# A change to a kernel

A Trainium2 kernel in raw Bass. Each change is traced through the code before it is run; then its result is given, and at the end why.

## The inputs

From the reference program:

~~~python
kernel_name = 'mk_flamingo_gated_d1_seqx_r4_3f2243'
~~~

The reference program's inputs, by name, type and shape:

~~~text
x: float32 [8, 112, 512]
ctx_2048: float32 [8, 375, 512]
g_xattn: float32 [1]
g_ffn: float32 [1]
L0_xattn_ln_w: float32 [512]
L0_xattn_ln_b: float32 [512]
L0_xattn_wq: float32 [2048, 512]
L0_xattn_wq_scale: float32 []
L0_xattn_q_in_scale: float32 [512]
L0_xattn_wqx: float32 [2048, 512]
L0_xattn_wqx_scale: float32 []
L0_xattn_qx_in_scale: float32 [512]
L0_xattn_wk: float32 [1024, 512]
L0_xattn_wk_scale: float32 []
L0_xattn_k_in_scale: float32 [512]
L0_xattn_wv: float32 [1024, 512]
L0_xattn_wv_scale: float32 []
L0_xattn_v_in_scale: float32 [512]
L0_xattn_w_kv_x: float32 [2048, 512]
L0_xattn_qln_w: float32 [128]
L0_xattn_qln_b: float32 [128]
L0_xattn_kln_w: float32 [128]
L0_xattn_kln_b: float32 [128]
L0_xattn_qxln_w: float32 [128]
L0_xattn_qxln_b: float32 [128]
L0_xattn_kxln_w: float32 [128]
L0_xattn_kxln_b: float32 [128]
L0_xattn_wproj: float32 [512, 4096]
L0_xattn_proj_w_scale: float32 []
L0_xattn_proj_in_scale: float32 []
L0_xattn_proj_smooth: float32 [4096]
L0_ffn_Wr: float32 [512, 8]
L0_ffn_Wg: float32 [8, 512, 512]
L0_ffn_Wu: float32 [8, 512, 512]
L0_ffn_Wd: float32 [8, 512, 512]
~~~

## The kernel

This version passes the check below. Parts that the changes do not touch are left out, as marked.

~~~python
from contextlib import ExitStack
import concourse.bass as bass
from concourse import mybir
F32 = mybir.dt.float32
F32R = mybir.dt.float32r
BF16 = mybir.dt.bfloat16
U16 = mybir.dt.uint16
U32 = mybir.dt.uint32
ALU = mybir.AluOpType
ACT = mybir.ActivationFunctionType
AX = mybir.AxisListType.X
P = 128
B, T, D = 8, 112, 512
TC, NC = 375, 3
CT = TC // NC
KB = D // P
NH, G, HD = 16, 8, 128
HPG = NH // G
GP = 4
HP = NH // GP
NT = B * T
EX, FF = 8, 512
FB = FF // P
HALF = NT // 2
TJ = NT // P
GROUP = ((0, 4), (4, TJ))
TI = 2 * TJ + EX - 1
# ... lines 28 to 31 left out
CQ, CQX, CK, CKX, CVX, CV = 0, 512, 1024, 1280, 1536, 1792
WC = 2048
USED = ((CQ, CQX), (CQX, CK), (CK, CKX), (CV, WC), (CKX, CV))
# ... lines 35 to 39 left out
def transformer_block(nc, x, ctxT, vecs, scalars, smooth, w_in, wproj, Wr, Wg, Wu, Wd, out):
    catd = nc.dram_tensor("cat_scratch", (GP * B, P, 8 * T), BF16)
    cat_w = catd.ap() if hasattr(catd, "ap") else catd
    normed = nc.dram_tensor("normed_rows", (NT, D), F32).ap()
    with ExitStack() as top:
# ... lines 45 to 54 left out
        ident = sb(top, "ident", [P, P])
# ... lines 56 to 61 left out
        with ExitStack() as c:
            xq = sb(c, "xq", [P, 4, KB, NT], BF16)
# ... lines 64 to 67 left out
            attention(nc, c, sb, ps, sem, x, vecs, scalars, smooth, ctxT, wproj, cat_w, vec, scal, gate,
                      proj_scale, ident, mhalf, epst, xq, smi, weights, shared, wp_load, cat_load, results)
        with ExitStack() as c:
            projected_experts(nc, c, sb, ps, sem, x, wproj, cat_w, (Wg, Wu, Wd), Wr, ident, mhalf, proj_scale,
                              gate, shared, wp_load, cat_load, results, normed, out)
class CentredWeights:
# ... lines 74 to 84 left out
    def means(self, v, g, k):
        mean = self.mean[:, bass.ds(k, 1), :].rearrange("p a b -> p (a b)")
# ... lines 87 to 89 left out
        v.tensor_reduce(mean, self.raw[:, bass.ds(k, 1), 0:LNC].rearrange("p a (h d) -> p (a h) d", d=HD),
                        AX, ALU.add).then_inc(self.sum, 1)
        v.wait_ge(self.sum, 4 * g + k + 1)
        v.tensor_tensor(mean, mean, self.wmul[:, bass.ds(k, 1), :].rearrange("p a b -> p (a b)"),
                        ALU.mult).then_inc(self.mu, 1)
    def centre(self, act, g, k, part):
# ... lines 96 to 98 left out
        block_k = bass.ds(k, 1)
        for h in range(4 * part, 4 * part + 4):
            cols = self.raw[:, block_k, h * HD:(h + 1) * HD].rearrange("p a b -> p (a b)")
            mean = self.mean[:, block_k, h:h + 1].rearrange("p a b -> p (a b)")
            if h < CKX // HD:
                n = 0 if h < CQX // HD else 1 if h < CK // HD else 2
                act.activation(cols, cols, ACT.Identity, bias=mean, scale=self.wsc[:, n, block_k])
            else:
                act.activation(cols, cols, ACT.Identity, bias=mean)
        if part == 2:
            cols = self.raw[:, block_k, CV:WC].rearrange("p a b -> p (a b)")
            act.activation(cols, cols, ACT.Copy, scale=self.wsc[:, 3, block_k]).then_inc(self.cen, 1)
class SplitWeights:
    def __init__(self, c, sb, sem):
        self.raw = [sb(c, f"raw_{n}", [P, KB, FF]) for n in "gud"]
        self.hi = [sb(c, f"hi_{n}", [P, 2 * KB, FF], F32R) for n in "gud"]
        self.lo = [sb(c, f"lo_{n}", [P, 2 * KB, FF], F32R) for n in "gud"]
# ... lines 116 to 122 left out
    def slot(self, half, e, n):
        at = (e + 1) % 2 * KB
        return flat(half[n][:, at:at + KB, :])
    def low(self, v, e, n):
        v.wait_ge(self.h_done[n], e + 1)
        v.tensor_tensor(self.slot(self.lo, e, n), flat(self.raw[n][:, :, :]),
                        self.slot(self.hi, e, n).bitcast(F32), ALU.subtract).then_inc(self.l_done[n], 1)
class Results:
# ... lines 131 to 138 left out
    def exponents(self, v, t):
# ... lines 140 to 146 left out
        v.tensor_scalar(e[:, :].bitcast(U16), e[:, :].bitcast(U16), TINY, UP, ALU.max, ALU.add).then_inc(self.rnd, 1)
    def rounded(self, v, t):
        v.wait_ge(self.rnd, 3 * t + 2)
        y = self.y[t % 2]
        v.tensor_tensor(y[:, :], y[:, :], self.e[:, :], ALU.add).then_inc(self.rnd, 1)
# ... lines 152 to 157 left out
def normed_rows(shared):
    return shared[:, KB * WC - TJ * D:].rearrange("p (j d) -> p j d", j=TJ)
def normed_channels(shared):
    return shared[:, 0:KB * NT].rearrange("p (k n) -> p k n", k=KB)
def flat(ap):
    return ap.rearrange("p a b -> p (a b)")
def cat_tile(shared):
    return shared[:, 4 * D:4 * D + B * 4 * T].bitcast(BF16).rearrange("p (b n) -> p b n", b=B)
# ... lines 166 to 189 left out
def attention(nc, c, sb, ps, sem, x, vecs, scalars, smooth, ctxT, wproj, catd, vec, scal, gate,
              proj_scale, ident, mhalf, epst, xq, smi, weights, shared, wp_load, cat_load, results):
# ... lines 192 to 217 left out
    at = HP * TC
    valx = work[:, at:at + 2 * NC * 256].rearrange("p (a k n) -> p a k n", a=2, k=NC)
    at += 2 * NC * 256
    pcrossT = work[:, at:at + NC * HP * T].rearrange("p (k h t) -> p k h t", k=NC, h=HP)
    xs = work[:, 0:TJ * D].rearrange("p (j d) -> p j d", j=TJ)
# ... lines 223 to 234 left out
    bank = ps(c, "bank", [P, 8, 512])
    p_proj = bank[:, 0:2, :]
    p_tr = bank[:, 2:4, :]
    p_self = bank[:, 4, :]
    p_cross = bank[:, 5:7, :]
    p_out = bank[:, 7, :]
    pt = bank[:, :, :].rearrange("p (k a) n -> p k (a n)", k=KB)
# ... lines 242 to 255 left out
    y_done = sem(c, "y_done")
# ... lines 257 to 300 left out
    def own_columns(eng, k):
        eng.wait_ge(weights.mu, k + 1)
        for n, (lo, hi) in enumerate(USED[:3]):
            heads = w_raw[:, k, lo:hi].rearrange("p (h d) -> p h d", d=HD)
            mean = weights.mean[:, k, lo // HD:hi // HD].unsqueeze(2).to_broadcast([P, (hi - lo) // HD, HD])
            eng.scalar_tensor_tensor(out=heads, in0=heads, scalar=weights.wsc[:, n, k:k + 1], in1=mean,
                                     op0=ALU.mult, op1=ALU.add)
        cols = w_raw[:, k, CV:WC]
        eng.tensor_scalar(cols, cols, weights.wsc[:, 3, k:k + 1], None, ALU.mult).then_inc(w_cen, 1)
    def split_low(eng, n):
        lo, hi = USED[n]
        return eng.tensor_tensor(w_lo[:, :, lo:hi], w_raw[:, :, lo:hi], w_hi[:, :, lo:hi].bitcast(F32), ALU.subtract)
    @block.sync
    def _(sp):
# ... lines 315 to 325 left out
        tokens = x.rearrange("b t d -> (b t) d")
        sp.dma_start(xs[:, 0, :], tokens[0:P, :]).then_inc(x_in[0], 16)
# ... lines 328 to 330 left out
        for j in range(1, TJ):
            sp.dma_start(xs[:, j, :], tokens[j * P:(j + 1) * P, :]).then_inc(x_in[j], 16)
# ... lines 333 to 338 left out
        for gp in range(GP):
# ... lines 340 to 347 left out
            else:
# ... lines 349 to 351 left out
                for n in range(4):
                    sp.dma_start(shared[:, n * D:(n + 1) * D], wproj[0, n]).then_inc(wp_load[n], 16)
# ... lines 354 to 361 left out
    def _(pool):
        pool.sem_inc(cl_done, 3)
        pool.memset(ident[:, :], 0.0).then_inc(pool_self, 1)
# ... lines 365 to 367 left out
        pool.affine_select(out=ident[:, :], in_=ident[:, :], compare_op=ALU.not_equal, fill=1.0,
                           base=0, pattern=[[-1, P]], channel_multiplier=1).then_inc(const_done, 1)
        for j in range(TJ):
            one = slice(j, j + 1)
# ... lines 372 to 377 left out
        def rstd(s, j):
            rows, lo, hi = STAT[j]
# ... lines 380 to 383 left out
            pool.tensor_tensor(va[0:rows, lo:hi], ss[0:rows, lo:hi], epst[0:rows, lo:hi],
                               ALU.add).then_inc(va_done, 1)
# ... lines 386 to 390 left out
            pool.tensor_tensor(rs[0:rows, lo:hi], va[0:rows, lo:hi], mhalf[0:rows, lo:hi],
# ... lines 392 to 421 left out
    def _(act):
# ... lines 423 to 428 left out
        def w_high(g, n, change):
# ... lines 430 to 436 left out
            lo, hi = USED[n]
            act.activation(w_hi[:, :, lo:hi], w_raw[:, :, lo:hi], ACT.Copy).then_inc(wh_done[n], 1)
        def c_high(s, k):
            act.wait_ge(c_in_done[k], 16 * (lin(s) + 1))
            act.wait_ge(pj_rdy, pj_no(before(s), 3 + k))
            act.activation(flat(c_hi[:, k, :, :]), flat(c_raw[:, k, :, :]), ACT.Copy).then_inc(ch_done, 1)
        def squares(s, j, n):
# ... lines 444 to 449 left out
            act.activation(sq[:, j % 2, 0:n], p_proj[:, j % 2, 0:n], ACT.Square,
                           scale=float(HD) ** -0.5).then_inc(pj_done, 1)
        def summed_squares(s, j):
            act.wait_ge(va_done, st_no(before(s), j))
            act.wait_ge(pj_done, pj_no(s, j) - 1)
            rows, lo, hi = STAT[j]
            kept = sqx if j >= 3 else sq[:, j % 2, :]
            for h in range(hi - lo):
                part = slice(h * HD, (h + 1) * HD)
                last = act.activation(kept[0:rows, part], p_proj[0:rows, j % 2, part], ACT.Square,
                                      scale=float(HD) ** -0.5, accum_out=ss[0:rows, lo + h:lo + h + 1])
            last.then_inc(pj_done, 1)
        def take(s, j):
            bank, par = p_proj[:, j % 2, :], s[1] % 2
# ... lines 464 to 468 left out
            if j < 2:
                act.activation((nq, nqx)[j][:, :], bank, ACT.Copy)
                squares(s, j, 512)
            elif j == 2:
                act.wait_ge(ou_rdy, 2 * lin(s))
                own = act.activation(val[0:T, par, :], bank[0:T, 256:512], ACT.Copy)
                if has_tile(s):
                    act.activation(nk[:, :], bank[:, 0:256], ACT.Copy)
# ... lines 477 to 479 left out
            else:
                act.activation(nkx[0:CT, j - 3, :], bank[0:CT, 0:256], ACT.Copy)
                act.activation(valx[0:CT, par, j - 3, :], bank[0:CT, 256:512], ACT.Copy)
                summed_squares(s, j)
        def turned(t, n):
# ... lines 485 to 491 left out
            if n >= 3:
                act.activation(kxT[:, n - 3, :], turn_bank(n)[:, 0:TC], ACT.Identity, bias=b,
                               scale=w).then_inc(t_done, 1)
# ... lines 495 to 499 left out
            act.activation(dst[:, u % 2, :, T - own:T], src[:, :, 0:own], ACT.Identity, bias=b, scale=w)
            act.activation(dst[:, 1 - u % 2, :, 0:P - own], src[:, :, own:P], ACT.Identity, bias=b,
                           scale=w).then_inc(t_done, 1)
# ... lines 503 to 516 left out
        def scaled_inputs(k):
            for n in range(4):
                last = act.activation(xq[:, n, k, :], pt[:, k, 0:NT], ACT.Identity, bias=xof[:, n, k:k + 1],
                                      scale=xsc[:, n, k:k + 1])
            last.then_inc(y_done, 1)
# ... lines 522 to 592 left out
        for j in range(TJ):
            act.wait_ge(rstd_done, j + 1)
            act.activation(xs[:, j, :], xs[:, j, :], ACT.Identity, bias=shift[:, j:j + 1],
                           scale=root[:, j:j + 1]).then_inc(normed, 1)
# ... lines 597 to 599 left out
    def _(pe):
# ... lines 601 to 605 left out
        def of_tokens(out, n, rows, lo, w, g, *blocks):
            if g is not None:
                for block in blocks: pe.wait_ge(wh_done[block], g + 1)
            for i in range(2 * KB):
# ... lines 610 to 612 left out
                m = pe.matmul(out, xqs[:, n, k, 0:rows], (w_hi, w_lo)[i // KB][:, k, lo:lo + w],
                              start=(i == 0), stop=(i == 2 * KB - 1))
            return m
        def project(s, j, g=None):
            pe.wait_ge(pj_done, pj_no(s, j) - (1 if j == 0 and s == (0, 1) else 2))
            bank = p_proj[:, j % 2, :]
            if j == 0 or not has_tile(s):
                pe.wait_ge(xqs_done, lin(s) + 1)
            if s == FIRST and j == 3:
                pe.wait_ge(y_done, 1)
            if j < 2:
                m = of_tokens(bank, j, P, (CQ, CQX)[j], 512, g, j)
            elif j == 2:
                if has_tile(s):
                    of_tokens(bank[:, 0:256], 2, P, CK, 256, g, 2)
                m = of_tokens(bank[0:T, 256:512], 3, T, CV, 256, g, 3)
            else:
# ... lines 630 to 632 left out
                for i in range(3 * KB):
# ... lines 634 to 637 left out
                    m = pe.matmul(bank[0:CT, :], a[:, ch, k, :], w[:, k, CKX:CV],
# ... lines 639 to 651 left out
        def turn(t, n):
            pe.wait_ge(ln_done, st_no(t, (0, 1, 2, 5, 5)[n]))
            bank_free(t, n)
            if n < 3:
                src = (nq, nqx, nk)[n]
                for h in range((4, 4, 2)[n]):
                    m = pe.transpose(turn_bank(n)[:, h * P:(h + 1) * P], src[:, h * P:(h + 1) * P], ident[:, :])
            else:
                for k in range(NC):
                    m = pe.transpose(turn_bank(n)[:, k * CT:(k + 1) * CT],
                                     nkx[0:CT, k, (n - 3) * P:(n - 2) * P], ident[0:CT, 0:CT])
# ... lines 663 to 677 left out
        def turn_self(t):
            pe.wait_ge(ns_done, lin(t) + 2)
            bank_free(t, 5)
            for h in range(HP):
                m = pe.transpose(p_tr[0:T, 0, h * T:(h + 1) * T], pself[0:T, h, :], ident[0:T, 0:T])
            m.then_inc(tr_rdy, 1)
        def turn_cross(t, h):
            pe.wait_ge(nx_done, 4 * (lin(t) + 1) + h + 1)
            bank_free(t, 6 + h)
            for k in range(NC):
                m = pe.transpose(p_tr[0:CT, 1 - h % 2, k * T:(k + 1) * T], pcross[0:T, h, k * CT:(k + 1) * CT],
                                 ident[0:T, 0:T])
# ... lines 690 to 765 left out
        for j in range(TJ):
            pe.wait_ge(normed, j + 1)
            for k in range(KB):
                m = pe.transpose(pt[:, k, j * P:(j + 1) * P], xs[:, j, k * P:(k + 1) * P], ident[:, :])
# ... lines 770 to 772 left out
    def _(v):
# ... lines 774 to 780 left out
        CH = 3
        def smooth_of(g):
            v.wait_ge(ya_done, 2 * B * g + 2)
            v.tensor_copy(smg[:, :], smi[:, bass.ds(g, 1), :].rearrange("p a b -> p (a b)"))
# ... lines 785 to 787 left out
        def w_low_half(g, n, half):
            v.wait_ge(wh_done[n], g + 1)
            (lo, hi), ks = USED[n], slice(2 * half, 2 * half + 2)
            last = v.tensor_tensor(w_lo[:, ks, lo:hi], w_raw[:, ks, lo:hi], w_hi[:, ks, lo:hi].bitcast(F32),
# ... lines 792 to 799 left out
        def statistics(j):
# ... lines 801 to 806 left out
            v.tensor_scalar(mv[:, j, 1:2], mv[:, j, 1:2], 1.0 + EPS, EPS * EPS, ALU.mult,
                            ALU.add).then_inc(stat_done, 1)
# ... lines 809 to 816 left out
        def other_columns():
# ... lines 818 to 820 left out
            link(v.tensor_reduce(mean, heads, AX, ALU.add))
            link(v.tensor_scalar(mean, mean, -1.0 / HD, None, ALU.mult))
            v.tensor_tensor(heads, heads, mean.unsqueeze(3).to_broadcast([P, KB, 2, HD]), ALU.add).then_inc(wx_cen, 1)
        def scales_of_weights():
# ... lines 825 to 829 left out
            for n, (lo, hi) in enumerate(((0, 4), (4, 8), (8, 10))):
                last = v.tensor_scalar(wmul[:, :, lo:hi], wsc[:, n, :].unsqueeze(2).to_broadcast([P, KB, hi - lo]),
# ... lines 832 to 841 left out
        def own_means(k):
            mean = weights.mean[:, k, 0:CKX // HD]
            v.wait_ge(weights.in_done[k], 32)
            v.tensor_reduce(mean, w_raw[:, k, 0:CKX].rearrange("p (h d) -> p h d", d=HD),
                            AX, ALU.add).then_inc(weights.sum, 1)
            v.wait_ge(weights.sum, k + 1)
            v.tensor_tensor(mean, mean, weights.wmul[:, k, 0:CKX // HD], ALU.mult).then_inc(weights.mu, 1)
        def rounding(u, half, first, last):
            y = xq[:, :, 2 * half:2 * half + 2, u * P:(u + 1) * P]
            e = re[:, :, :, :]
            v.wait_ge(y_done, 2 * half + 2)
            for n in range(first, last + 1):
# ... lines 854 to 856 left out
                elif n == 1:
                    ins = v.tensor_scalar(e.bitcast(U16), e.bitcast(U16), TINY, UP, ALU.max, ALU.add)
                else:
                    ins = v.tensor_tensor(y, y, e, (ALU.add, ALU.subtract)[n - 2])
# ... lines 861 to 872 left out
        def sums(s, j):
            rows, lo, hi = STAT[j]
# ... lines 875 to 877 left out
            v.tensor_reduce(ss[0:rows, lo:hi],
                            sq[0:rows, j % 2, 0:(hi - lo) * HD].rearrange("p (h d) -> p h d", d=HD),
                            AX, ALU.add).then_inc(rd_done, 1)
        def scale(s, j):
            rows, lo, hi = STAT[j]
# ... lines 883 to 885 left out
            v.tensor_tensor(buf, buf, rs[0:rows, lo:hi].unsqueeze(2).to_broadcast([rows, hi - lo, HD]),
# ... lines 887 to 928 left out
        def last_step(s, t, g, change):
# ... lines 930 to 942 left out
            scale(s, 3)
# ... lines 944 to 949 left out
            scale(s, 4)
            if change == "keys":
                w_low_half(g, 1, 1)
                smoothed(t, 1)
                scale(s, 5)
                w_low(g, 2)
                w_low(g, 3)
            else:
                scale(s, 5)
                smoothed(t, 1)
        def step(s, t, g, change, k):
# ... lines 961 to 980 left out
            if A: scale(s, 0)
# ... lines 982 to 986 left out
            if A: scale(s, 1)
# ... lines 988 to 991 left out
            if A: scale(s, 2)
            if Q and not A: smoothed(t, 0)
            if A: inputs((s[0], s[1] + 1))
            if A: scale(s, 3)
            if spread: rounding(s[1] + 2, 1, 0, 1)
            if Q: smoothed(t, 1)
            if A: scale(s, 4)
            if change is None and g is not None and s[1] <= KB: weights.means(v, g, s[1] - 1)
            if change == "queries": w_low(g, 0)
            if A: scale(s, 5)
# ... lines 1002 to 1005 left out
            if change == "first":
                w_low(g, 4)
                own_means(3)
                for j in range(KB):
                    own_columns(v, j)
                rounding(0, 0, 0, 3)
                rounding(0, 1, 0, 3)
                inputs(s)
                for n in range(4):
                    w_low(g, n)
                rounding(1, 0, 0, 3)
                rounding(1, 1, 0, 3)
                inputs((s[0], s[1] + 1))
                constants()
                smooth_of(g)
                v.sem_inc(rd_done, 3)
                for j in (3, 4, 5, 0, 1, 2):
                    scale(s, j)
                rounding(2, 0, 0, 3)
                rounding(2, 1, 0, 3)
        for j in range(TJ):
            statistics(j)
        scales_of_inputs()
        scales_of_weights()
        other_columns()
        own_means(0)
        own_means(1)
        own_means(2)
        passes(v, step)
STAT = ((P, 0, 4), (P, 4, 8), (P, 8, 10), (CT, 10, 12), (CT, 12, 14), (CT, 14, 16))
def projected_experts(nc, c, sb, ps, sem, x, wproj, catd, W, Wr, ident, mhalf, proj_scale, gate,
                      shared, w_load, cat_load, results, normed, out):
    NB, LB = 8, 4
    N = 2 * NB
    M = N * GP // 2
    CH = 2 * TJ
    wr = sb(c, "wr", [P, KB, EX])
    x1 = sb(c, "x1", [P, TJ, D])
    ffn = SplitWeights(c, sb, sem)
    hi, lo, l_done = ffn.hi, ffn.lo, ffn.l_done
    w_raw = shared[:, 0:4 * D].rearrange("p (r d) -> p r d", r=4)
    odd = sb(c, "p_cat", [P, B * NB * T], BF16)
    cat = (cat_tile(shared), odd[:, :].rearrange("p (b n) -> p b n", b=B))
    xs = normed_rows(shared)
    xT = normed_channels(shared)
    st = sb(c, "st1", [P, TJ, 6])
    mv = sb(c, "mv1", [P, TJ, 2])
    rstd = sb(c, "rstd1", [P, TJ])
    shift = sb(c, "shift", [P, TJ])
    acc = ps(c, "p_acc", [P, TJ, D])
# ... lines 1056 to 1061 stand in the diff
    pr = sb(c, "pr", [P, TJ, EX])
    m1 = sb(c, "m1", [P, TJ])
    idx = sb(c, "idx", [P, TJ, EX], U32)
    idf = sb(c, "idf", [P, TJ, 2])
    one_hot = sb(c, "one_hot", [P, 2, TJ, EX])
    chosen = sb(c, "chosen", [P, TJ, EX], BF16)
    full = sb(c, "full", [P, EX, TJ])
    n_tiles = sb(c, "n_tiles", [P, EX])
    upto = sb(c, "upto", [P, EX, EX])
    ends = sb(c, "ends", [P, EX + 1])
    of_tile = sb(c, "of_tile", [P, TI])
    tab = sb(c, "tab", [P, TI + EX], U32)
    place = sb(c, "place", [P, TJ, EX])
    picked = sb(c, "picked", [P, 2, TJ, EX])
    slot_f = sb(c, "slot_f", [P, CH])
    slot = sb(c, "slot", [P, CH], U32)
    lane = sb(c, "lane", [P, CH], U32)
    tile = sb(c, "tile", [P, CH], U32)
    lane_f = sb(c, "lane_f", [P, CH], BF16)
    tile_f = sb(c, "tile_f", [P, CH])
    g_rest = sb(c, "g_rest", [P, 3, CH])
    g_part = sb(c, "g_part", [P, 3, CH], BF16)
    blk = sb(c, "blk", [P, 2, TI])
    row = sb(c, "row", [P, TI])
    of_row = sb(c, "of_row", [P, 2, TI], U32)
    gate_of = sb(c, "gate_of", [P, 2, TI])
    expert_no = sb(c, "expert_no", [P, EX])
    tile_no = sb(c, "tile_no", [P, TI])
    lane_no = sb(c, "lane_no", [P, P])
    lane_bf = sb(c, "lane_bf", [P, P], BF16)
    block_row = sb(c, "block_row", [P, TJ])
    block_no = sb(c, "block_no", [P, 2, TJ])
    part_no = sb(c, "part_no", [P, 1])
    le = sb(c, "le", [P, EX, EX])
    tri = sb(c, "tri", [P, P])
    tri_bf = sb(c, "tri_bf", [P, P], BF16)
    ones_bf = sb(c, "ones_bf", [P, P], BF16)
    minus = sb(c, "minus", [P, P], F32R)
    def in_odd(at, n, dt):
        return odd[:, at:at + n] if dt is BF16 else odd[:, at:at + 2 * n].bitcast(dt)
    y = in_odd(0, 2 * D, F32).rearrange("p (r d) -> p r d", r=2)
    lane_hot = in_odd(4 * D, CH * P, BF16).rearrange("p (n l) -> p n l", n=CH)
    at = 4 * D + CH * P
    tile_hot = in_odd(at, CH * TI, F32).rearrange("p (n i) -> p n i", n=CH)
    at += 2 * CH * TI
    where = in_odd(at, CH * 2 * TI, BF16).rearrange("p (n a i) -> p n a i", n=CH, a=2)
    at += CH * 2 * TI
    share = in_odd(at, CH * 3 * TI, BF16).rearrange("p (n a i) -> p n a i", n=CH, a=3)
    at += CH * 3 * TI
    past = in_odd(at, TI * EX, F32).rearrange("p (i e) -> p i e", i=TI)
    xr = shared[:, 0:3 * D].rearrange("p (r d) -> p r d", r=3)
    xh = sb(c, "xh", [P, 2, D], F32R)
    xl = sb(c, "xl", [P, 2, D], F32R)
    sg, up_out, hf = (results.held[:, 2 * k * FF:2 * (k + 1) * FF].bitcast(F32) for k in range(3))
# ... lines 1116 to 1121 stand in the diff
    wr_in = sem(c, "wr_in")
    hi_done = sem(c, "ph_done")
    lo_done = sem(c, "pl_done")
    cr_done = sem(c, "cr_done")
    mm_done = sem(c, "pm_done")
    acc_done = sem(c, "acc_done")
    x1_done = sem(c, "x1_done")
    bn_done = sem(c, "bn_done")
    ag_done = sem(c, "ag_done")
    stat_done = sem(c, "stat_done1")
    rstd_pow = sem(c, "rstd_pow")
    rstd_done = sem(c, "rstd_done1")
    norm_done = sem(c, "norm_done1")
    tr_done = sem(c, "tr_done1")
    xT_done = sem(c, "xT_done")
    lg_rdy = sem(c, "lg_rdy")
    normed_kept = sem(c, "normed_kept")
    out_kept = sem(c, "out_kept")
    const_done = sem(c, "const_done2")
    pool_self = sem(c, "pool_self2")
    top_cen = sem(c, "top_cen")
    ex_done = sem(c, "lg_exp")
    chosen_done = sem(c, "chosen_done")
    rank_rdy = sem(c, "rank_rdy")
    tab_done = sem(c, "tab_done")
    hot_done = sem(c, "hot_done")
    where_rdy = sem(c, "where_rdy")
    row_done = sem(c, "row_done")
    share_done = sem(c, "share_done")
    share_rdy = sem(c, "share_rdy")
    gate_done = sem(c, "gate_done")
    dve = sem(c, "dve_chain2")
    xr_in = [sem(c, f"xr_in{r}") for r in range(3)]
    tx_rdy = sem(c, "tx_rdy")
    xh_done = sem(c, "xh_done")
    sx_rdy = sem(c, "sx_rdy2")
    xl_done = sem(c, "xl_done")
    g_rdy = sem(c, "g_rdy")
    u_rdy = sem(c, "u_rdy")
    sg_done = sem(c, "sg_done")
    up_done = sem(c, "up_done")
    hf_done = sem(c, "hf_done")
    th_rdy = sem(c, "th_rdy")
    hh_done = sem(c, "hh_done")
    sh_rdy = sem(c, "sh_rdy")
    hl_done = sem(c, "hl_done")
    dn_rdy = sem(c, "dn_rdy")
    y_done = sem(c, "y_done2")
    added = sem(c, "added")
    block = c.enter_context(nc.Block())
    tokens = out.rearrange("b t d -> (b t) d")
    @block.sync
    def _(sp):
# ... lines 1175 to 1201 left out
        out_b = tokens.rearrange("(j p) d -> p j d", p=P)
# ... lines 1203 to 1211 left out
    def _(pool):
# ... lines 1213 to 1226 left out
        pool.memset(ones_bf[:, :], 1.0).then_inc(pool_self, 1)
        pool.memset(ends[:, 0:1], 0.0).then_inc(pool_self, 1)
        pool.wait_ge(pool_self, 10)
        pool.affine_select(out=le[:, :, :], in_=le[:, :, :], compare_op=ALU.is_ge, fill=0.0, base=0,
                           pattern=[[1, EX], [-1, EX]], channel_multiplier=0).then_inc(pool_self, 1)
        pool.affine_select(out=tri[:, :], in_=tri[:, :], compare_op=ALU.is_gt, fill=0.0, base=0,
                           pattern=[[1, P]], channel_multiplier=-1).then_inc(pool_self, 1)
        pool.memset(block_row[:, 0:1], -1.0).then_inc(const_done, 1)
        pool.wait_ge(pool_self, 12)
        pool.tensor_scalar(minus[:, :], ident[:, :], -1.0, None, ALU.mult).then_inc(const_done, 1)
        pool.tensor_copy(tri_bf[:, :], tri[:, :]).then_inc(const_done, 1)
        pool.tensor_copy(lane_bf[:, :], lane_no[:, :]).then_inc(const_done, 1)
        for j in range(TJ):
            one = slice(j, j + 1)
            pool.wait_ge(stat_done, j + 1)
            pool.tensor_tensor(rstd[:, one], mv[:, j, 1:2], mhalf[:, 0:1], ALU.pow).then_inc(rstd_pow, 1)
            pool.wait_ge(rstd_pow, j + 1)
            pool.tensor_tensor(shift[:, one], mv[:, j, 0:1], rstd[:, one], ALU.mult).then_inc(rstd_done, 1)
        def gather(i):
            if i >= 3:
                pool.wait_ge(tx_rdy, i - 2)
            pool.indirect_dma_start(
                out=xr[:, i % 3, :], out_offset=None, in_=normed[:, :],
                in_offset=bass.IndirectOffsetOnAxis(ap=of_row[:, 0, i:i + 1], axis=0)).then_inc(xr_in[i % 3], 16)
        def product(i):
            pool.wait_ge(sg_done, i + 1)
            pool.wait_ge(up_done, i + 1)
            if i >= 1:
                pool.wait_ge(th_rdy, i)
            pool.tensor_tensor(hf[:, :], sg[:, :], up_out[:, :], ALU.mult).then_inc(hf_done, 1)
        def add(i):
            pool.wait_ge(y_done, i + 1)
            if i >= 1:
                pool.wait_ge(added, 16 * i)
            pool.indirect_dma_start(
                out=tokens[:, :], out_offset=bass.IndirectOffsetOnAxis(ap=of_row[:, 1, i:i + 1], axis=0),
                in_=y[:, i % 2, :], in_offset=None, bounds_check=NT - 1, oob_is_err=False,
                compute_op=ALU.add).then_inc(added, 16)
        pool.wait_ge(normed_kept, 32)
        pool.wait_ge(row_done, 1)
        for i in range(3):
            gather(i)
        pool.wait_ge(row_done, 2)
        pool.wait_ge(out_kept, 32)
        for i in range(TI):
            product(i)
            if i >= 1:
# ... lines 1274 to 1281 stand in the diff
            act.wait_ge(w_load[m % 4], 16 * (m // 4 + 1))
            if m >= 8:
                act.wait_ge(mm_done, m - 7)
            act.activation(w_half(hi, m), w_raw[:, m % 4, :], ACT.Copy).then_inc(hi_done, 1)
        def first_expert_high(n):
            act.wait_ge(ffn.load[n], 16)
            act.activation(ffn.slot(hi, 0, n), flat(ffn.raw[n][:, :, :]), ACT.Copy).then_inc(ffn.h_done[n], 1)
        for m in range(M):
            weights_high(m)
            if m in (18, 20, 22):
                first_expert_high((m - 18) // 2)
        def rows_normed(j):
            act.wait_ge(rstd_done, j + 1)
            act.activation(xs[:, j, :], x1[:, j, :], ACT.Identity, bias=shift[:, j:j + 1],
                           scale=rstd[:, j:j + 1]).then_inc(norm_done, 1)
        def channels(j):
            act.wait_ge(tr_done, j + 1)
            act.activation(xT[:, :, j * P:(j + 1) * P], acc[:, j, :].rearrange("p (k t) -> p k t", k=KB),
                           ACT.Copy).then_inc(xT_done, 1)
        act.wait_ge(lo_done, M)
        rows_normed(0)
        rows_normed(1)
        for j in range(TJ - 3):
            channels(j)
            rows_normed(j + 2)
        channels(TJ - 3)
        rows_normed(TJ - 1)
        channels(TJ - 2)
        channels(TJ - 1)
        act.wait_ge(top_cen, 1)
        act.activation(pr[:, :, :], pr[:, :, :], ACT.Exp).then_inc(ex_done, 1)
        def rows_high(i):
            act.wait_ge(tx_rdy, i + 1)
            if i >= 2:
                act.wait_ge(u_rdy, i - 1)
            act.activation(xh[:, i % 2, :], p_x[:, :], ACT.Copy).then_inc(xh_done, 1)
        def rows_low(i):
            act.wait_ge(sx_rdy, i + 1)
            act.activation(xl[:, i % 2, :], p_x[:, :], ACT.Copy).then_inc(xl_done, 1)
        def gated(i):
            act.wait_ge(g_rdy, i + 1)
            if i >= 1:
                act.wait_ge(hf_done, i)
            act.activation(sg[:, :], pg[:, :], ACT.Silu).then_inc(sg_done, 1)
        def upward(i):
            act.wait_ge(u_rdy, i + 1)
            if i >= 1:
                act.wait_ge(hf_done, i)
            act.activation(up_out[:, :], pu[:, :], ACT.Copy).then_inc(up_done, 1)
        def inner_high(i):
# ... lines 1332 to 1350 stand in the diff
            gated(i)
            if i >= 1:
                inner_low(i - 1)
            upward(i)
# ... lines 1355 to 1364 stand in the diff
        def ready(m):
            pe.wait_ge(hi_done, m + 1)
            pe.wait_ge(lo_done, m + 1)
            pe.wait_ge(cr_done, m + 1)
        def block_of(m, j):
            for part, half in enumerate((hi, lo)):
                mm = pe.matmul(acc[:, j, :], catr(m)[:, j * P:(j + 1) * P], w_half(half, m),
                               start=(m == 0 and part == 0), stop=(m == M - 1 and part == 1),
                               skip_group_check=True)
            return mm
        for m in range(M - LB):
            ready(m)
            for j in range(TJ):
                mm = block_of(m, j)
            mm.then_inc(mm_done, 1)
        def last_blocks(j):
            for m in range(M - LB, M):
                if j == 0:
                    ready(m)
                mm = block_of(m, j)
            mm.then_inc(acc_done, 1)
        def turn_normed(j):
            pe.wait_ge(norm_done, j + 1)
            for k in range(KB):
                t = pe.transpose(acc[:, j, k * P:(k + 1) * P], xs[:, j, k * P:(k + 1) * P], ident[:, :])
            t.then_inc(tr_done, 1)
        def logits(j):
            pe.wait_ge(xT_done, j + 1)
            for k in range(KB):
                mm = pe.matmul(acc[:, j, 0:EX], xT[:, k, j * P:(j + 1) * P], wr[:, k, :],
                               start=(k == 0), stop=(k == KB - 1))
            mm.then_inc(lg_rdy, 1)
        pe.wait_ge(wr_in, 16)
        last_blocks(0)
        last_blocks(1)
        for j in range(2, TJ):
            last_blocks(j)
            if j >= 3:
                logits(j - 3)
            turn_normed(j - 2)
        turn_normed(TJ - 2)
        logits(TJ - 3)
        turn_normed(TJ - 1)
        logits(TJ - 2)
        logits(TJ - 1)
        pe.wait_ge(const_done, 4)
        pe.wait_ge(chosen_done, TJ - 1)
        last = TJ - 1
        ranks = p_rank[:, 0:TJ * EX].rearrange("p (j e) -> p j e", e=EX)
        for j in range(last):
            pe.matmul(p_count[:, 0:EX], ones_bf[:, :], chosen[:, j, :], start=(j == 0), stop=False)
        pe.matmul(ranks[:, 0:last, :], tri_bf[:, :], chosen[:, 0:last, :], start=True, stop=False,
                  skip_group_check=True)
        for j in range(last - 1):
            pe.matmul(ranks[:, j + 1:last, :], ones_bf[:, :],
                      chosen[:, j, :].unsqueeze(1).to_broadcast([P, last - 1 - j, EX]),
                      start=False, stop=(j == last - 2), skip_group_check=True)
        for j in range(last):
            pe.matmul(ranks[:, last, :], ones_bf[:, :], chosen[:, j, :], start=(j == 0), stop=False,
                      skip_group_check=True)
        pe.wait_ge(chosen_done, TJ)
        pe.matmul(p_count[:, 0:EX], ones_bf[:, :], chosen[:, last, :], start=False, stop=True)
        pe.matmul(ranks[:, last, :], tri_bf[:, :], chosen[:, last, :], start=False, stop=True,
                  skip_group_check=True).then_inc(rank_rdy, 1)
        pe.wait_ge(hot_done, 1)
        for n in range(CH):
            mm = pe.matmul(p_where, lane_hot[:, n, :], flat(where[:, n, :, :]), start=(n == 0), stop=(n == CH - 1))
        mm.then_inc(where_rdy, 1)
        def gates_to_rows():
            pe.wait_ge(share_done, 1)
            for n in range(CH):
                mm = pe.matmul(p_share, lane_hot[:, n, :], flat(share[:, n, :, :]), start=(n == 0),
                               stop=(n == CH - 1))
            mm.then_inc(share_rdy, 1)
        def turn_rows(i):
            pe.wait_ge(xr_in[i % 3], 16 * (i // 3 + 1))
            if i >= 1:
                pe.wait_ge(xl_done, i)
            for k in range(KB):
                mm = pe.matmul(p_x[:, k * P:(k + 1) * P], xr[:, i % 3, k * P:(k + 1) * P], ident[:, :],
                               start=(k == 0), stop=False, is_transpose=True, skip_group_check=True)
            mm.then_inc(tx_rdy, 1)
        def rest_of_rows(i):
            pe.wait_ge(xh_done, i + 1)
            pe.matmul(p_x[:, :], minus[:, :], xh[:, i % 2, :], start=False, stop=True,
                      skip_group_check=True).then_inc(sx_rdy, 1)
        def turn_inner(i):
# ... lines 1452 to 1465 stand in the diff
                    a, w = ((a_hi, hi), (a_hi, lo), (a_lo, hi))[m]
                    mm = pe.matmul(bank[:, :], a[:, k * P:(k + 1) * P],
                                   w[n][:, bass.ds(at + k, 1), :].rearrange("p a f -> p (a f)"),
                                   start=(k == 0 and m == 0), stop=(k == KB - 1 and m == 2))
            return mm
        def weights_of(i):
            split = pe.value_load(tab[0:1, i:i + 1], min_val=1, max_val=EX)
            return pe.snap((split & 1) * KB, min_val=0, max_val=KB), split
        at, split = {}, {}
        pe.wait_ge(tab_done, 1)
        at[0], split[0] = weights_of(0)
        turn_rows(0)
        rest_of_rows(0)
        for i in range(TI):
            pe.wait_ge(xl_done, i + 1)
            pe.wait_ge(l_done[0], split[i])
            if i >= 1:
                pe.wait_ge(sg_done, i)
            products(pg, xh[:, i % 2, :], xl[:, i % 2, :], 0, at[i], range(KB)).then_inc(g_rdy, 1)
            if i == 0:
                gates_to_rows()
            if i >= 1:
                rest_of_inner(i - 1)
                pe.wait_ge(up_done, i)
            pe.wait_ge(l_done[1], split[i])
            products(pu, xh[:, i % 2, :], xl[:, i % 2, :], 1, at[i], range(KB)).then_inc(u_rdy, 1)
            pe.wait_ge(l_done[2], split.pop(i))
            if i + 1 < TI:
                turn_rows(i + 1)
            if i >= 1:
                pe.wait_ge(hl_done, i)
                if i >= 2:
                    pe.wait_ge(y_done, i - 1)
                products(pd, hh[:, :], hl[:, :], 2, at[i - 1], (0, 1))
            if i + 1 < TI:
                rest_of_rows(i + 1)
                at[i + 1], split[i + 1] = weights_of(i + 1)
            if i >= 1:
# ... lines 1504 to 1512 stand in the diff
        def link(ins):
            count[0] += 1
            ins.then_inc(dve, 1)
            v.wait_ge(dve, count[0])
        def weights_low(m):
            r = m // NB % 2
            v.wait_ge(cat_load[r], 16 * (m // N + 1))
            if m >= 4:
                v.wait_ge(mm_done, m - 3)
            v.tensor_scalar(catr(m).rearrange("p (b t) -> p b t", b=B),
                          cat[r][:, :, m % NB * T:(m % NB + 1) * T], FP8_MAX, -FP8_MAX,
                            ALU.min, ALU.max).then_inc(cr_done, 1)
            v.wait_ge(hi_done, m + 1)
            v.tensor_tensor(w_half(lo, m), w_raw[:, m % 4, :], w_half(hi, m).bitcast(F32),
                            ALU.subtract).then_inc(lo_done, 1)
        for m in range(M):
            if m in (2, 4):
                results.exponents(v, GP * B - 2 + (m - 2) // 2)
                results.rounded(v, GP * B - 2 + (m - 2) // 2)
            weights_low(m)
            if m in (19, 21, 23):
                ffn.low(v, 0, (m - 19) // 2)
        def residual(j):
            v.wait_ge(acc_done, j + 1)
            v.scalar_tensor_tensor(out=x1[:, j, :], in0=acc[:, j, :], scalar=proj_scale[:, 0:1],
                                   in1=x1[:, j, :], op0=ALU.mult, op1=ALU.add).then_inc(x1_done, 1)
            v.wait_ge(x1_done, j + 1)
            v.bn_stats(st[:, j, :], x1[:, j, :]).then_inc(bn_done, 1)
            v.wait_ge(bn_done, j + 1)
            v.bn_aggr(mv[:, j, :], st[:, j, :]).then_inc(ag_done, 1)
            v.wait_ge(ag_done, j + 1)
            v.tensor_scalar(mv[:, j, 0:1], mv[:, j, 0:1], -1.0, None, ALU.mult)
            v.tensor_scalar(mv[:, j, 1:2], mv[:, j, 1:2], EPS, None, ALU.add).then_inc(stat_done, 1)
        def route(j):
            v.wait_ge(lg_rdy, j + 1)
            lp = acc[:, j, 0:EX]
            link(v.max(top[:, j, :], lp))
            link(v.max_index(idx[:, j, :], top[:, j, :], lp))
            link(v.tensor_copy(idf[:, j, :], idx[:, j, 0:2]))
            link(v.tensor_tensor(one_hot[:, :, j, :], expert_no[:, :].unsqueeze(1).to_broadcast([P, 2, EX]),
                                 idf[:, j, :].unsqueeze(2).to_broadcast([P, 2, EX]), ALU.is_equal))
            v.tensor_tensor(chosen[:, j, :], one_hot[:, 0, j, :], one_hot[:, 1, j, :],
                            ALU.add).then_inc(chosen_done, 1)
        def centre_logits():
            v.tensor_tensor(pr[:, :, :], top[:, :, :], top[:, :, 0:1].to_broadcast([P, TJ, EX]),
                            ALU.subtract).then_inc(top_cen, 1)
        def slots():
# ... lines 1560 to 1562 left out
            link(v.tensor_reduce(n_tiles[:, :], full[:, :, :], AX, ALU.add))
            link(v.tensor_tensor(upto[:, :, :], n_tiles[:, :].unsqueeze(1).to_broadcast([P, EX, EX]),
                                 le[:, :, :], ALU.mult))
            link(v.tensor_reduce(ends[:, 1:], upto[:, :, :], AX, ALU.add))
            ranks = p_rank[:, 0:TJ * EX].rearrange("p (b e) -> p b e", e=EX)
            link(v.scalar_tensor_tensor(out=place[:, :, :],
                                        in0=ends[:, 0:EX].unsqueeze(1).to_broadcast([P, TJ, EX]),
                                        scalar=float(P), in1=ranks, op0=ALU.mult, op1=ALU.add))
# ... lines 1571 to 1573 left out
            link(v.tensor_reduce(slot_f[:, :], picked[:, :, :, :].rearrange("p r j e -> p (r j) e"), AX, ALU.add))
# ... lines 1575 to 1588 left out
        def rows():
            v.wait_ge(where_rdy, 1)
            link(v.tensor_scalar(blk[:, 0, :], p_where[:, TI:], float(P), -float(P), ALU.mult, ALU.add))
            link(v.scalar_tensor_tensor(out=row[:, :], in0=blk[:, 0, :], scalar=0.0, in1=p_where[:, 0:TI],
                                        op0=ALU.max, op1=ALU.add))
            v.tensor_copy(of_row[:, 0, :], row[:, :]).then_inc(row_done, 1)
            link(v.tensor_scalar(blk[:, 1, :], blk[:, 0, :], 0.0, 2.0 * NT, ALU.is_lt, ALU.mult))
            link(v.tensor_tensor(row[:, :], row[:, :], blk[:, 1, :], ALU.add))
            v.tensor_copy(of_row[:, 1, :], row[:, :]).then_inc(row_done, 1)
        def tiles():
            link(v.tensor_tensor(past, ends[:, 1:].unsqueeze(1).to_broadcast([P, TI, EX]),
                                 tile_no[:, :].unsqueeze(2).to_broadcast([P, TI, EX]), ALU.is_le))
            link(v.tensor_reduce(of_tile[:, :], past, AX, ALU.add))
            link(v.tensor_scalar(of_tile[:, :], of_tile[:, :], EX - 1.0, 1.0, ALU.min, ALU.add))
            v.tensor_copy(tab[:, 0:TI], of_tile[:, :])
            v.tensor_copy(tab[:, TI:], ends[:, 1:]).then_inc(tab_done, 1)
        def gates():
            v.wait_ge(ex_done, 1)
            link(v.tensor_reduce(m1[:, :], pr[:, :, :], AX, ALU.add))
# ... lines 1608 to 1610 left out
            link(v.tensor_tensor(m1[:, :], pr[:, :, 0], pr[:, :, 1], ALU.add))
# ... lines 1612 to 1624 left out
        def gates_of_rows():
            v.wait_ge(share_rdy, 1)
            link(v.tensor_copy(gate_of[:, 1, :], p_share[:, 0:TI]))
            link(v.tensor_tensor(gate_of[:, 1, :], gate_of[:, 1, :], p_share[:, TI:2 * TI], ALU.add))
            v.tensor_tensor(gate_of[:, 0, :], gate_of[:, 1, :], p_share[:, 2 * TI:], ALU.add).then_inc(gate_done, 1)
        def split(e, n, done):
            v.wait_ge(ffn.load[n], 16 * (e + 1))
            if done is not None:
                v.wait_ge((g_rdy, u_rdy, dn_rdy)[n], done)
            v.tensor_copy(ffn.slot(hi, e, n), flat(ffn.raw[n][:, :, :])).then_inc(ffn.h_done[n], 1)
# ... lines 1635 to 1660 left out
def kernel(**inputs):
# ... lines 1662 to 1668 left out
    vecs = np.concatenate(
        [channels(a[L + n]) for n in ("ln_w", "ln_b", "q_in_scale", "qx_in_scale", "k_in_scale", "v_in_scale")]
        + [a[L + n].reshape(P, 1) for n in ("qln_w", "qln_b", "kln_w", "kln_b",
                                            "qxln_w", "qxln_b", "kxln_w", "kxln_b")], axis=1)
# ... lines 1673 to 1678 left out
    w_in = np.concatenate([w.reshape(GP, n, KB, P).transpose(0, 3, 2, 1) for w, n in parts], axis=3)
    order = (1, 2, 0, 3)
    wproj = a[L + "wproj"].T.reshape(2, GP, 2, HPG, P, D).transpose(*order, 4, 5).reshape(GP, 8, P, D)
# ... lines 1682 to 1694 left out
    o = nc.dram_tensor("out_0", (B, T, D), F32, kind="ExternalOutput").ap()
# ... lines 1696 to 1698 left out
~~~

## The check

Each version is built for the chip and then run in the instruction-level simulator with its race detector on. The run must end, and the outputs must be finite and agree with the reference within bounds. A version can fail by a data race, a semaphore race, a deadlock, NaN or inf, wrong values, a read of memory that it has not written, or a refusal by the build. The simulator fills memory that was never written with NaN and refuses most reads of bytes that still belong to an earlier tile.

## Change 1, to the kernel above

~~~diff
--- before.py
+++ after.py
@@ -1056,6 +1056,10 @@
     p_row = ps(c, "p_row", [P, 512])
     def w_half(half, m):
         return half[m // KB % 2][:, m % KB, :]
+    def inner_banks(i):
+        if i < TI - 1:
+            return ((p_h, slice(0, FF)),)
+        return ((p_h, slice(0, FF // 2)), (p_x, slice(FF // 2, FF)))
     def catr(m):
         return flat((hi, lo)[m // 2 % 2][2][:, 0:KB, :])[:, m % 2 * NT:(m % 2 + 1) * NT]
     top = sb(c, "top", [P, TJ, EX])
@@ -1116,6 +1120,7 @@
     hh = sb(c, "hh", [P, D], F32R)
     hl = sb(c, "hl", [P, D], F32R)
     p_count, p_rank, pg, pu, pd, p_x, p_h = (acc[:, j, :] for j in range(TJ))
+    OUT_BANKS = ((pg, slice(0, D // 2)), (pu, slice(D // 2, D)))
     p_where = p_row[:, 0:2 * TI]
     p_share = p_row[:, 64:64 + 3 * TI]
     x_in = sem(c, "x_in_p")
@@ -1274,8 +1279,14 @@
                 add(i - 1)
             if i + 3 < TI:
                 gather(i + 3)
-        add(TI - 1)
-        pool.wait_ge(added, 16 * TI)
+        pool.wait_ge(added, 16 * (TI - 1))
+        for n, (bank, cols) in enumerate(OUT_BANKS):
+            pool.wait_ge(y_done, TI + n)
+            pool.indirect_dma_start(
+                out=tokens[:, :], out_offset=bass.IndirectOffsetOnAxis(ap=of_row[:, 1, TI - 1:TI], axis=0),
+                in_=y[:, (TI - 1) % 2, cols], in_offset=None, bounds_check=NT - 1, oob_is_err=False,
+                element_offset=n * (D // 2), compute_op=ALU.add).then_inc(added, 16)
+        pool.wait_ge(added, 16 * (TI + 1))
     @block.scalar
     def _(act):
         def weights_high(m):
@@ -1332,19 +1343,27 @@
             act.wait_ge(th_rdy, i + 1)
             if i >= 1:
                 act.wait_ge(dn_rdy, i)
-            act.activation(hh[:, :], p_h[:, :], ACT.Copy).then_inc(hh_done, 1)
+            for bank, cols in inner_banks(i):
+                act.activation(hh[:, cols], bank[:, cols], ACT.Copy).then_inc(hh_done, 1)
         def inner_low(i):
-            act.wait_ge(sh_rdy, i + 1)
-            if i >= 1:
-                act.wait_ge(dn_rdy, i)
-            act.activation(hl[:, :], p_h[:, :], ACT.Copy).then_inc(hl_done, 1)
+            for n, (bank, cols) in enumerate(inner_banks(i)):
+                act.wait_ge(sh_rdy, i + 1 + n)
+                if i >= 1:
+                    act.wait_ge(dn_rdy, i)
+                act.activation(hl[:, cols], bank[:, cols], ACT.Copy).then_inc(hl_done, 1)
         def result(i):
             act.wait_ge(dn_rdy, i + 1)
             if i == 0:
                 act.wait_ge(gate_done, 1)
             if i >= 2:
                 act.wait_ge(added, 16 * (i - 1))
-            act.activation(y[:, i % 2, :], pd[:, :], ACT.Copy, scale=gate_of[:, 0, i:i + 1]).then_inc(y_done, 1)
+            if i < TI - 1:
+                act.activation(y[:, i % 2, :], pd[:, :], ACT.Copy, scale=gate_of[:, 0, i:i + 1]).then_inc(y_done, 1)
+                return
+            for n, (bank, cols) in enumerate(OUT_BANKS):
+                act.wait_ge(dn_rdy, TI + n)
+                act.activation(y[:, i % 2, cols], bank[:, cols], ACT.Copy,
+                               scale=gate_of[:, 0, i:i + 1]).then_inc(y_done, 1)
         rows_high(0)
         rows_low(0)
         for i in range(TI):
@@ -1355,10 +1374,11 @@
             if i + 1 < TI:
                 rows_high(i + 1)
                 rows_low(i + 1)
-            if i >= 1:
+            if 1 <= i < TI - 1:
                 result(i - 1)
             inner_high(i)
         inner_low(TI - 1)
+        result(TI - 2)
         result(TI - 1)
     @block.tensor
     def _(pe):
@@ -1452,14 +1472,18 @@
             pe.wait_ge(hf_done, i + 1)
             if i >= 1:
                 pe.wait_ge(hl_done, i)
+            banks = inner_banks(i)
             for k in range(FB):
-                mm = pe.matmul(p_h[:, k * P:(k + 1) * P], hf[:, k * P:(k + 1) * P], ident[:, :],
-                               start=(k == 0), stop=False, is_transpose=True, skip_group_check=True)
+                bank = banks[k * len(banks) // FB][0]
+                mm = pe.matmul(bank[:, k * P:(k + 1) * P], hf[:, k * P:(k + 1) * P], ident[:, :],
+                               start=(k * len(banks) % FB == 0), stop=False, is_transpose=True,
+                               skip_group_check=True)
             mm.then_inc(th_rdy, 1)
         def rest_of_inner(i):
-            pe.wait_ge(hh_done, i + 1)
-            pe.matmul(p_h[:, :], minus[:, :], hh[:, :], start=False, stop=True,
-                      skip_group_check=True).then_inc(sh_rdy, 1)
+            for n, (bank, cols) in enumerate(inner_banks(i)):
+                pe.wait_ge(hh_done, i + 1 + n)
+                pe.matmul(bank[:, cols], minus[:, :], hh[:, cols], start=False, stop=True,
+                          skip_group_check=True).then_inc(sh_rdy, 1)
         def products(bank, a_hi, a_lo, n, at, ks):
             for k in ks:
                 for m in range(3):
@@ -1504,9 +1528,15 @@
                 products(pd, hh[:, :], hl[:, :], 2, at.pop(i - 1), (2, 3)).then_inc(dn_rdy, 1)
             turn_inner(i)
         rest_of_inner(TI - 1)
-        pe.wait_ge(hl_done, TI)
-        pe.wait_ge(y_done, TI - 1)
-        products(pd, hh[:, :], hl[:, :], 2, at.pop(TI - 1), range(FB)).then_inc(dn_rdy, 1)
+        pe.wait_ge(hl_done, TI + 1)
+        for bank, cols in OUT_BANKS:
+            for k in range(FB):
+                for m in range(3):
+                    a, w = ((hh, hi), (hh, lo), (hl, hi))[m]
+                    mm = pe.matmul(bank[:, cols], a[:, k * P:(k + 1) * P],
+                                   w[2][:, bass.ds(at[TI - 1] + k, 1), cols].rearrange("p a f -> p (a f)"),
+                                   start=(k == 0 and m == 0), stop=(k == FB - 1 and m == 2))
+            mm.then_inc(dn_rdy, 1)
     @block.vector
     def _(v):
         count = [0]
~~~

### Trace

1. The diff, hunk by hunk.
 - `inner_banks(i)`: one bank, `p_h`, before the last tile. For the last tile it gives `p_h` columns 0:256 and `p_x` columns 256:512.
 - `OUT_BANKS`: `pg` columns 0:256 and `pu` columns 256:512.
 - Pool tail: `add(TI - 1)` becomes two half-width accumulating indirect DMAs. It touches `added`, `y_done`, `y` and `tokens`.
 - ACT: `inner_high`, `inner_low` and `result` loop over the halves. `result(TI - 2)` moves behind `inner_low(TI - 1)`.
 - PE: `turn_inner` and `rest_of_inner` go per bank. The last down product goes into `pg`/`pu`, `wait_ge(y_done, TI - 1)` is dropped, and `hl_done` is awaited at TI + 1.

2. Constants. NT = 896, TJ = 7, TI = 14 + 8 - 1 = 21, D = FF = 512, FB = 4. The last tile is i = 20. `acc` is seven 2 KiB slices: `p_count, p_rank, pg, pu, pd, p_x, p_h`, each its own bank. The new names allocate nothing. `inner_banks` reads `p_h` and `p_x` only when called, after the unpacking has bound them.

3. Trips 0 to 19 of the inner path. `banks` has length 1, so `k * 1 // 4` is 0 for k = 0..3, and `k % 4 == 0` starts only k = 0. `hh_done`, `sh_rdy` and `hl_done` rise once per trip. At i = 0 the wait is `hh_done >= 1`; at i = 10 it is 11. This matches the former code.

4. `turn_inner(20)`. `k * 2 // 4` gives 0, 0, 1, 1, so columns 0:256 go to `p_h` and 256:512 to `p_x`. The start flag holds at k = 0 and k = 2, the first write in each bank. Could ACT still be reading `p_x`? The last reader is `rows_low(20)`, and PE passed `wait_ge(xl_done, i + 1)` = 21 at the head of the trip. For `p_h` the last reader is `inner_low(19)`, closed by `wait_ge(hl_done, i)` = 20. Both are free.

5. Accumulation onto the transposed halves. `minus` times `hh[:, cols]` has start=False. The Trainium skill's PSUM page states that first_mm clears the bits of its own 2 KiB bank only, and that fp32 transposes set their output bits, so both halves add. With two banks, the k = 2 start cannot clear the `p_h` bits. N = 256 fits a bank.

6. Semaphores of the split inner stage. `inner_high(20)` waits th_rdy 21 and dn_rdy 20, then raises `hh_done` to 21 and 22. `rest_of_inner(20)` waits 21, writes `p_h`, and sets sh_rdy to 21; it then waits 22, writes `p_x`, and sets sh_rdy to 22. While PE writes `p_h`, ACT may read `p_x`: different banks, so no collision. ACT's `p_h` read finished with hh_done 21. `inner_low(20)` waits sh_rdy 21, then 22, and raises hl_done to 21 and 22. PE waits `hl_done >= TI + 1` = 22, so both halves of `hl` are complete, and `hh` with them. The overwrite of `hh` and `hl` against the products of tile 19 is closed by `wait_ge(dn_rdy, i)` = 20.

7. Are `pg` and `pu` free for the final product? Their readers are `gated(20)` (sg_done 21) and `upward(20)` (up_done 21). PE does not wait on these directly at the tail. `turn_inner(20)` waits hf_done 21, and Pool's `product(20)` waits sg_done 21 and up_done 21 before the instruction that raises it. The chain orders PE after both reads. The dropped `y_done` wait guarded `pd`, which has no new write.

8. The final product. The outer loop runs `pg`, then `pu`; each takes 12 matmuls with start at k = 0, m = 0 and stop at k = 3, m = 2. The stationary operand is always all of `hh`/`hl`, and the moving one is `w[2]` columns `cols`, so the halves are complete outputs. `at[TI - 1]` survives: the loop pops only i - 1, up to 19. Slicing `bass.ds(..., 1)` with partial columns and merging "p a f" has the form of `self.raw[:, block_k, CV:WC].rearrange(...)`. dn_rdy reaches 21, then 22.

9. dn_rdy has another waiter, `split(e, n, done)`, whose calls lie in lines left out. A `done` of 21 could now be met before the `pu` half has read `w[2]`. That would need a weight refill waiting on the very last tile. `of_tile` clamps trailing tiles to expert 8 and PE needs `l_done[2] >= split[20]` before that work, so with the last tile on expert 8 every split has finished by then. An earlier expert owning tile 20 would need every later expert empty.

10. Does the moved `result(19)` stall anything? Pool at i = 20 runs `product(20)` before `add(19)`, so hf_done 21 does not depend on y_done 20. PE's loop at i = 20 asks for y_done 19, from `result(18)` at ACT trip 19. ACT then does `inner_high(20)`, `inner_low(20)` and `result(19)`, which waits dn_rdy 20 and added 288, issued as `add(17)` in Pool trip 18. No cycle arises.

11. `result(20)`. It waits added 304, which is `add(18)`, the last reader of y slot 0. Then dn_rdy 21 lets it read `pg` and set y_done 21; dn_rdy 22 lets it read `pu` and set y_done 22. PE may write `pu` while ACT reads `pg`: separate banks. At trip i = 1 the result(0) path is unchanged.

12. Pool tail. `added >= 320` is `add(19)` complete, so the accumulate with possibly equal rows is ordered. Half 0 waits y_done 21 and half 1 waits 22. DMA 0 reads y columns 0:256 while ACT writes 256:512: disjoint bytes.

13. Both DMAs may be in flight together and nothing orders them. Do they touch the same bytes? The Trainium skill warns that an accumulate loses another write to the same bytes. Here the row indices are the same, but `element_offset` is 0 and 256 and each moves 256 columns, so the destinations are disjoint. `out=tokens[:, :]` keeps a row of 512, so the row step stays right. Whether a detector counts an indirect destination as the whole tensor is not shown; this stays a residual risk. They share `added`, yet the only later printed wait is 16 * 22 = 352, the full total, so no partial count can pass it.

14. Operand legality: Pool touches no PSUM in the added lines; ACT reads fp32 PSUM; the DMA source is SBUF float32. The Trainium skill does not say how `element_offset` is checked.

15. Weighing. No printed order is missing, and every count reaches its constant. The riskiest new access is the pair of overlapping accumulating DMAs into `tokens`, closed by `element_offset=n * (D // 2)` and the final wait of 352; next comes reuse of `pg`/`pu`, closed by hf_done 21. The forecast is that the version passes.

Verdict before the run: it passes the check (chance of passing: 75 in 100).

### Result

The version passed the check. It also gave the right result on a Trainium2 chip.

## Why change 1 passed

A near version failed with a data race:

~~~text
PsumBankConflict: PSUM bank conflict (core 0): PE WRITE(p_acc) and the earlier Activation READ(p_acc) both use PSUM bank 4, partitions 0-31, and nothing orders them: the earlier instruction is Activation instruction #1573 and engine PE is only synchronized with Activation instructions through #1572.
Prior Instruction I-14069 : ACT Activation wait:S[added]>=288 out=[dt.float32@p_cat_set+512:[[3584, 128], [1, 512]]] in=[dt.float32@p_acc_set+2048:[[3584, 128], [1, 512]], 0, dt.float32@gate_of_set+19:[[42, 128], [1, 1]], 0] func=ActivationFunctionType.Copy  update:S[y_done2]++1
[cut]
~~~

From that version to this one:

~~~diff
--- before.py
+++ after.py
@@ -1121,5 +1121,5 @@
     hl = sb(c, "hl", [P, D], F32R)
     p_count, p_rank, pg, pu, pd, p_x, p_h = (acc[:, j, :] for j in range(TJ))
-    OUT_BANKS = ((pg, slice(0, D // 2)), (pd, slice(D // 2, D)))
+    OUT_BANKS = ((pg, slice(0, D // 2)), (pu, slice(D // 2, D)))
     p_where = p_row[:, 0:2 * TI]
     p_share = p_row[:, 64:64 + 3 * TI]
~~~

The easiest place to break is PE's last product. The change drops `pe.wait_ge(y_done, TI - 1)` and moves `result(TI - 2)` behind `inner_low(TI - 1)`. PE's last wait on ACT is then `hl_done >= TI + 1` = 22, which covers `inner_low(20)` but not `result(19)`, the next ACT instruction, which still reads `pd`. The line that keeps this right is `OUT_BANKS = ((pg, slice(0, D // 2)), (pu, slice(D // 2, D)))`: neither bank is `pd`. Their last readers, `gated(20)` and `upward(20)`, precede `product(20)`, whose `hf_done` 21 is awaited in `turn_inner(20)`.

The near version used `pd` for the second half. Its message names an ACT copy with `added>=288`, source offset 2048 = 4 x 512 (bank 4, `pd`) and `gate_of_set+19`: this is `result(19)`. PE is ordered only through #1572, likely the second `hl_done` copy, and the read is #1573. In the original kernel the dropped `y_done` wait protected the full-width write to `pd`.

The deciding rule is in the message and the Trainium skill's PSUM page: two engines on one bank and quadrant need an order. Under that page such an overlap would also raise an error on trn2; no chip run of the near version is shown.

The trace in hindsight. Step 7 decided it: the dropped `y_done` wait "guarded `pd`, which has no new write", and `hf_done` 21 orders PE after both readers of `pg` and `pu`. Step 10 correctly placed `result(19)` behind `inner_low(20)` with `added` 288 = 16 x 18, the read that the near version's message names. Step 9 rested on the left-out `split` calls, and step 13 left open how an indirect destination is judged. The pass shows that the simulator accepted both half-width accumulates and `element_offset`; the right result on the chip is separate evidence for them.

To carry over. When a change drops a semaphore wait and moves the reader it covered, list every PSUM bank the later matmuls write and check that the last reader of each is still ordered before them by another wait.
